# Tensor-engine schedule: codebook-row transposes taken tile by tile as gathers land, and the routed-tile bound read ahead of the routed loops

A Trainium2 kernel in raw Bass, reviewed for correctness before it was run.

## The reference

~~~python
import numpy as np
import jax
import jax.numpy as jnp
def _softmax(x, axis=-1):
    return jax.nn.softmax(x, axis=axis)
def _gelu(x):
    return jax.nn.gelu(x, approximate=True)
def _silu(x):
    return jax.nn.silu(x)
def _sigmoid(x):
    return jax.nn.sigmoid(x)
def _layernorm(x, axis=-1, eps=1e-05):
    m = jnp.mean(x, axis=axis, keepdims=True)
    v = jnp.var(x, axis=axis, keepdims=True)
    return (x - m) / jnp.sqrt(v + eps)
def _scatter_add(tgt, idx, src, axis=0):
    return tgt.at[idx].add(src)
def _segment_sum(src, seg, n):
    return jax.ops.segment_sum(src, seg, n)
kernel_name = 'mk_lm_tower_d1_tok_ids1024_r4_5ba6ae'
def setup_inputs(seed: int=0):
    np.random.seed(seed)
    _w = jnp.asarray
    def _rec_inputs():
        import jax
        import jax.numpy as jnp
        _rk = jax.random.key(seed)
        x = jax.random.randint(jax.random.fold_in(_rk, 1), (2, 1024), 0, 2048, jnp.int32)
        return x
    x = _rec_inputs()
    def _L0_tok_setup():
        import jax, jax.numpy as jnp
        import numpy as np
        CODEBOOK_SIZE = 2048
        CODEBOOK_DIM = 256
        HIDDEN_DIM = 1024
        OUT_DIM = 256
        B, M = (32, 144)
        key = jax.random.key(seed)
        k_idx, k_cb, k_w1, k_w2 = jax.random.split(key, 4)
        index = jax.random.randint(k_idx, (B, M), 0, CODEBOOK_SIZE, dtype=jnp.int32)
        codebook = CODEBOOK_DIM ** 0.5 * jax.random.normal(k_cb, (CODEBOOK_SIZE, CODEBOOK_DIM), dtype=jnp.float32)
        s1 = 1.0 / np.sqrt(CODEBOOK_DIM)
        s2 = 1.0 / np.sqrt(HIDDEN_DIM)
        W1 = s1 * jax.random.normal(k_w1, (CODEBOOK_DIM, HIDDEN_DIM), dtype=jnp.float32)
        b1 = jnp.zeros((HIDDEN_DIM,), dtype=jnp.float32)
        W2 = s2 * jax.random.normal(k_w2, (HIDDEN_DIM, OUT_DIM), dtype=jnp.float32)
        b2 = jnp.zeros((OUT_DIM,), dtype=jnp.float32)
        return {'index': index, 'codebook': codebook, 'W1': W1, 'b1': b1, 'W2': W2, 'b2': b2}
    _L0_tok_all = _L0_tok_setup()
    _L0_tok_in = {k: v for k, v in _L0_tok_all.items() if k in ('codebook', 'W1', 'b1', 'W2', 'b2')}
    del _L0_tok_all
    def _L0_attn_setup():
        import jax, jax.numpy as jnp
        import numpy as np
        from jax import lax
        L, B, S, D, H = (2, 8, 512, 256, 256)
        LOG_H0 = float(np.log(0.5))
        def _log_g(x):
            return jnp.where(x >= 0, jnp.log(jnp.where(x >= 0, x + 0.5, 1.0)), -jax.nn.softplus(-x))
        def _mingru_layer(x, Wz, bz, Wh, bh):
            k = jnp.einsum('bsd,hd->bsh', x, Wz) + bz
            log_z = -jax.nn.softplus(-k)
            log_coeffs = -jax.nn.softplus(k)
            pre_h = jnp.einsum('bsd,hd->bsh', x, Wh) + bh
            log_values = log_z + _log_g(pre_h)
            Bq = x.shape[0]
            log_coeffs = jnp.pad(log_coeffs, ((0, 0), (1, 0), (0, 0)))
            log_values = jnp.concatenate([jnp.full((Bq, 1, log_values.shape[-1]), LOG_H0, dtype=log_values.dtype), log_values], axis=1)
            a_star = jnp.cumsum(log_coeffs, axis=1)
            log_h = a_star + lax.cumlogsumexp(log_values - a_star, axis=1)
            return jnp.exp(log_h)[:, 1:]
        key = jax.random.key(seed)
        ks = jax.random.split(key, 5)
        stdv = 1.0 / np.sqrt(D)
        u = lambda k, shp: jax.random.uniform(k, shp, jnp.float32, -stdv, stdv)
        return {'x': jax.random.normal(ks[0], (B, S, D), jnp.float32), 'Wz': u(ks[1], (L, H, D)), 'bz': u(ks[2], (L, H)), 'Wh': u(ks[3], (L, H, D)), 'bh': u(ks[4], (L, H))}
    _L0_attn_all = _L0_attn_setup()
    _L0_attn_in = {k: v for k, v in _L0_attn_all.items() if k in ('Wz', 'bz', 'Wh', 'bh')}
    del _L0_attn_all
    def _L0_ffn_setup():
        import jax, jax.numpy as jnp
        import numpy as np
        HIDDEN = 256
        INTER = 1024
        N_EXPERTS = 8
        def geglu(x, w1, w2, w3):
            return jax.nn.gelu(x @ w1, approximate=False) * (x @ w2) @ w3
        key = jax.random.key(seed)
        ks = jax.random.split(key, 8)
        s = 0.02
        x = jax.random.normal(ks[0], (2, 512, HIDDEN), dtype=jnp.float32)
        w1s = jax.random.normal(ks[1], (HIDDEN, INTER), dtype=jnp.float32) * s
        w2s = jax.random.normal(ks[2], (HIDDEN, INTER), dtype=jnp.float32) * s
        w3s = jax.random.normal(ks[3], (INTER, HIDDEN), dtype=jnp.float32) * s
        W1 = jax.random.normal(ks[4], (N_EXPERTS, HIDDEN, INTER), dtype=jnp.float32) * s
        W2 = jax.random.normal(ks[5], (N_EXPERTS, HIDDEN, INTER), dtype=jnp.float32) * s
        W3 = jax.random.normal(ks[6], (N_EXPERTS, INTER, HIDDEN), dtype=jnp.float32) * s
        Wg = jax.random.normal(ks[7], (HIDDEN, N_EXPERTS), dtype=jnp.float32) * s
        return {'x': x, 'w1s': w1s, 'w2s': w2s, 'w3s': w3s, 'W1': W1, 'W2': W2, 'W3': W3, 'Wg': Wg}
    _L0_ffn_all = _L0_ffn_setup()
    _L0_ffn_in = {k: v for k, v in _L0_ffn_all.items() if k in ('w1s', 'w2s', 'w3s', 'W1', 'W2', 'W3', 'Wg')}
    del _L0_ffn_all
    return {'x': x, 'L0_tok_codebook': _L0_tok_in['codebook'], 'L0_tok_W1': _L0_tok_in['W1'], 'L0_tok_b1': _L0_tok_in['b1'], 'L0_tok_W2': _L0_tok_in['W2'], 'L0_tok_b2': _L0_tok_in['b2'], 'L0_attn_Wz': _L0_attn_in['Wz'], 'L0_attn_bz': _L0_attn_in['bz'], 'L0_attn_Wh': _L0_attn_in['Wh'], 'L0_attn_bh': _L0_attn_in['bh'], 'L0_ffn_w1s': _L0_ffn_in['w1s'], 'L0_ffn_w2s': _L0_ffn_in['w2s'], 'L0_ffn_w3s': _L0_ffn_in['w3s'], 'L0_ffn_W1': _L0_ffn_in['W1'], 'L0_ffn_W2': _L0_ffn_in['W2'], 'L0_ffn_W3': _L0_ffn_in['W3'], 'L0_ffn_Wg': _L0_ffn_in['Wg']}
def reference(x, L0_tok_codebook, L0_tok_W1, L0_tok_b1, L0_tok_W2, L0_tok_b2, L0_attn_Wz, L0_attn_bz, L0_attn_Wh, L0_attn_bh, L0_ffn_w1s, L0_ffn_w2s, L0_ffn_w3s, L0_ffn_W1, L0_ffn_W2, L0_ffn_W3, L0_ffn_Wg):
    import jax
    import jax.numpy as jnp
    def _L0_tok_ref(index, codebook, W1, b1, W2, b2):
        import jax, jax.numpy as jnp
        import numpy as np
        CODEBOOK_SIZE = 2048
        CODEBOOK_DIM = 256
        HIDDEN_DIM = 1024
        OUT_DIM = 256
        B, M = (32, 144)
        quantized = jnp.take(codebook, index, axis=0)
        h = jax.nn.gelu(jnp.einsum('bmd,dh->bmh', quantized, W1) + b1)
        rec = jnp.einsum('bmh,ho->bmo', h, W2) + b2
        return rec
    def _L0_attn_ref(x, Wz, bz, Wh, bh):
        import jax, jax.numpy as jnp
        import numpy as np
        from jax import lax
        L, B, S, D, H = (2, 8, 512, 256, 256)
        LOG_H0 = float(np.log(0.5))
        def _log_g(x):
            return jnp.where(x >= 0, jnp.log(jnp.where(x >= 0, x + 0.5, 1.0)), -jax.nn.softplus(-x))
        def _mingru_layer(x, Wz, bz, Wh, bh):
            k = jnp.einsum('bsd,hd->bsh', x, Wz) + bz
            log_z = -jax.nn.softplus(-k)
            log_coeffs = -jax.nn.softplus(k)
            pre_h = jnp.einsum('bsd,hd->bsh', x, Wh) + bh
            log_values = log_z + _log_g(pre_h)
            Bq = x.shape[0]
            log_coeffs = jnp.pad(log_coeffs, ((0, 0), (1, 0), (0, 0)))
            log_values = jnp.concatenate([jnp.full((Bq, 1, log_values.shape[-1]), LOG_H0, dtype=log_values.dtype), log_values], axis=1)
            a_star = jnp.cumsum(log_coeffs, axis=1)
            log_h = a_star + lax.cumlogsumexp(log_values - a_star, axis=1)
            return jnp.exp(log_h)[:, 1:]
        h = x
        for l in range(Wz.shape[0]):
            h = _mingru_layer(h, Wz[l], bz[l], Wh[l], bh[l])
        return h
    def _L0_ffn_ref(x, w1s, w2s, w3s, W1, W2, W3, Wg):
        import jax, jax.numpy as jnp
        import numpy as np
        HIDDEN = 256
        INTER = 1024
        N_EXPERTS = 8
        def geglu(x, w1, w2, w3):
            return jax.nn.gelu(x @ w1, approximate=False) * (x @ w2) @ w3
        B, T, C = x.shape
        xf = x.reshape(-1, C)
        shared = geglu(xf, w1s, w2s, w3s)
        logits = xf @ Wg
        idx = jnp.argmax(logits, axis=-1)
        final = jnp.zeros_like(xf)
        for e in range(N_EXPERTS):
            y = geglu(xf, W1[e], W2[e], W3[e])
            final = final + jnp.where((idx == e)[:, None], y, 0.0)
        return (shared + final).reshape(B, T, C)
    h = _L0_tok_ref(x, L0_tok_codebook, L0_tok_W1, L0_tok_b1, L0_tok_W2, L0_tok_b2)
    h = h + _L0_attn_ref(_layernorm(h, axis=-1), L0_attn_Wz, L0_attn_bz, L0_attn_Wh, L0_attn_bh)
    h = h + _L0_ffn_ref(_layernorm(h, axis=-1), L0_ffn_w1s, L0_ffn_w2s, L0_ffn_w3s, L0_ffn_W1, L0_ffn_W2, L0_ffn_W3, L0_ffn_Wg)
    return h
_drawn_inputs = setup_inputs
def setup_inputs(seed=0):
    import zlib
    import numpy as np
    out = dict(_drawn_inputs(seed))
    spreads = {'L0_tok_b1': (0.0, 0.8), 'L0_tok_b2': (0.0, 0.8)}
    factors = {'L0_attn_Wz': 8.0,
     'L0_attn_bz': 21.489,
     'L0_attn_bh': 8.0,
     'L0_ffn_w1s': 8.0,
     'L0_ffn_w2s': 8.0,
     'L0_ffn_w3s': 8.0,
     'L0_ffn_W1': 8.0,
     'L0_ffn_W2': 8.0,
     'L0_ffn_W3': 8.0,
     'L0_ffn_Wg': 8.0}
    for name, (base, spread) in spreads.items():
        noise = np.random.default_rng([zlib.crc32(name.encode()), seed]).standard_normal(out[name].shape)
        drawn = base * np.exp(spread * noise) if base else spread * noise
        out[name] = jnp.asarray(drawn.astype(out[name].dtype))
    for name, factor in factors.items():
        out[name] = (out[name] * factor).astype(out[name].dtype)
    return out
~~~

## The kernel before

This version passed the check below.

Parts that the change does not touch are left out, as marked.

~~~python
from contextlib import ExitStack
import concourse.bass as bass
from concourse import mybir
P = 128
ALU = mybir.AluOpType
ACT = mybir.ActivationFunctionType
AX = mybir.AxisListType.X
F32 = mybir.dt.float32
F32R = mybir.dt.float32r
I32 = mybir.dt.int32
U16 = mybir.dt.uint16
EPS = 1e-5
H0 = 0.5
def build(nc, idx, codebook, tok_w1, tok_b1, tok_w2, tok_b2, gru_wz, gru_bz, gru_wh, gru_bh,
          w1s, w2s, w3s, ew1, ew2, ew3, wg, out):
    TILES = idx.shape[1]
    D = codebook.shape[1]
    KD = D // P
    HID = tok_w1.shape[2]
    HC = HID // P
    NB = 512
    BT = NB // P
    BLOCKS = TILES // BT
    LAYERS = gru_wz.shape[1]
    BATCH = 2
    SB = BLOCKS // BATCH
    EXPERTS = ew1.shape[0]
    XT = TILES + EXPERTS - 1
    FRONT = TILES // 2
    PEELED = 4
    BACK = TILES - FRONT
    SURE = FRONT + TILES
    END = FRONT + XT
    SPLITS = EXPERTS + 2
    NH = HID // NB
    WCH = KD * HID
    PART = 3 * WCH
    SLOT = 2 * PART
    GW = LAYERS * KD * D
    x_sorted = nc.dram_tensor("x_sorted", [XT * P, D], F32, kind="Internal").ap()
    y_sorted = nc.dram_tensor("y_sorted", [XT * P, D], F32, kind="Internal").ap()
    with ExitStack() as ctx:
# ... lines 43 to 56 left out
        def sem(name):
            return ctx.enter_context(nc.semaphore(name))
# ... lines 59 to 64 left out
        K = 1024
# ... lines 66 to 73 left out
        RG = 3
        HF = 2
# ... lines 76 to 117 left out
        TE = TILES * EXPERTS
# ... lines 119 to 148 left out
        ps = ctx.enter_context(nc.psum_tensor("ps", [P, 8, NB], F32))
        idx_land = sem("idx_land"); small_land = sem("small_land"); b_land = sem("b_land")
        stage_land = [sem(f"stage_land{c}") for c in range(3)]
        expert_land = [sem(f"expert_land{c}") for c in range(3)]
        q_land = [sem(f"q_land{b}") for b in range(BLOCKS)]
        zeroed = sem("zeroed"); y_zeroed = sem("y_zeroed"); zero_set = sem("zero_set")
        pool_const = sem("pool_const"); dve_const = sem("dve_const")
        w1_hi = sem("w1_hi"); w1_lo = sem("w1_lo"); w2_hi = sem("w2_hi"); w2_lo = sem("w2_lo"); gru_hi = sem("gru_hi"); gru_lo = sem("gru_lo")
        qT_ps = sem("qT_ps"); qT_hi = sem("qT_hi"); qT_lo = sem("qT_lo")
        h_ps = sem("h_ps"); h_gelu = sem("h_gelu"); h_hi = sem("h_hi"); h_lo = sem("h_lo")
        rec_ps = sem("rec_ps"); rec_done = sem("rec_done"); bn_done = sem("bn_done"); mv_done = sem("mv_done")
# ... lines 160 to 165 left out
        logit_ps = sem("logit_ps"); logits_taken = sem("logits_taken"); onehot_done = sem("onehot_done"); rank_ps = sem("rank_ps"); onehot_steps = sem("onehot_steps")
        router = sem("router"); routed = sem("routed"); scattered = sem("scattered")
        x_land = sem("x_land"); x_ps = sem("x_ps"); xT_hi = sem("xT_hi"); xT_lo = sem("xT_lo")
        a_ps = sem("a_ps"); b_ps = sem("b_ps"); gelu_done = sem("gelu_done"); g_done = sem("g_done")
# ... lines 170 to 185 left out
        UNITS = len(units)
        def pair(u):
            return 2 * ((u - UNITS) % RG)
        last_unit = {(layer, b): u for u, (layer, b, hc) in enumerate(units)}
        def back_of(engine):
            engine.wait_ge(routed, 1)
            return engine.value_load(turns[0:1, END:END + 1], min_val=0, max_val=END - SURE) + SURE
        finishes = [slice(b * BT, (b + 1) * BT) for b in range(BLOCKS - 1)] + [slice(t, t + 1) for t in range(TILES - BT, TILES)]
        CHUNKS = 2 * HC
        FLIP = 3
# ... lines 196 to 201 left out
        FLIP_AFTER = HC // 2 + 1
        block = ctx.enter_context(nc.Block())
        @block.sync
        def _(sp):
# ... lines 206 to 210 left out
            sp.dma_start(wgs[:], wg).then_inc(small_land, 16)
            sp.wait_ge(q_land[0], 16 * BT)
            sp.dma_start(b2r[:], tok_b2.to_broadcast([P, D])).then_inc(small_land, 16)
            sp.dma_start(stage[:, 1, :], tok_w2.rearrange("p k n -> p (k n)")).then_inc(stage_land[1], 16)
            sp.dma_start(stage[:, 2, 0:GW], gru_wz.rearrange("p l k n -> p (l k n)")).then_inc(stage_land[2], 16)
            sp.dma_start(stage[:, 2, GW:2 * GW], gru_wh.rearrange("p l k n -> p (l k n)")).then_inc(stage_land[2], 16)
            sp.wait_ge(zero_set, 1)
            sp.wait_ge(qT_ps, 1)
            with sp.Fori(0, XT) as j:
                sp.dma_start(x_sorted[bass.ds(j * P, P), :], zero_row[:]).then_inc(zeroed, 16)
# ... lines 221 to 243 left out
            with sp.Fori(3, TILES) as j:
                sorted_rows(j)
            back = back_of(sp)
            with sp.Fori(TILES, XT) as j:
                with sp.If((back - FRONT - j) > 0):
                    sorted_rows(j)
            sp.wait_ge(x_ps, back)
            sp.dma_start(x_row[:], x_sorted[0:P, :]).then_inc(x_land, 16)
            for k in range(3):
                sp.wait_ge(y_taken, back + (k - 2))
                sp.dma_start(y_sorted[bass.ds(back * P + (k - 3 - FRONT) * P, P), :], y_row[:]).then_inc(y_stored, 16)
            out_v = out.rearrange("(t p) d -> p t d", p=P)
            for n, v in enumerate(finishes):
# ... lines 257 to 260 left out
        def _(pool):
            pool.memset(ident[:], 0.0).then_inc(pool_const, 1)
            pool.wait_ge(pool_const, 1)
            pool.affine_select(out=ident[:], in_=ident[:], compare_op=ALU.not_equal, fill=1.0, base=0,
                               pattern=[[-1, P]], channel_multiplier=1).then_inc(pool_const, 1)
            def gather(b):
                for i in range(BT):
                    pool.indirect_dma_start(
                        out=q[:, i, :], out_offset=None, in_=codebook,
                        in_offset=bass.IndirectOffsetOnAxis(ap=idx_sb[:, b * BT + i:b * BT + i + 1], axis=0),
                        bounds_check=codebook.shape[0] - 1, oob_is_err=True).then_inc(q_land[b], 16)
            pool.wait_ge(idx_land, 16)
            gather(0)
            pool.memset(zero_row[:], 0.0).then_inc(zero_set, 1)
            pool.memset(mhalf[:], -0.5).then_inc(pool_const, 1)
            pool.wait_ge(qT_ps, 2)
            gather(1)
            for c, need, parts, hi_done, lo_done in ((1, 16, w2p[:].rearrange("p a k n -> p a (k n)"), w2_hi, w2_lo),
                                                     (2, 32, gruw[:].rearrange("p a g l k n -> p a (g l k n)"), gru_hi, gru_lo)):
                pool.wait_ge(stage_land[c], need)
                pool.tensor_scalar(parts[:, 0], stage[:, c, :], 1.0, 1.0, ALU.mult, ALU.mult).then_inc(hi_done, 1)
                pool.wait_ge(hi_done, 1)
                pool.tensor_tensor(parts[:, 1], stage[:, c, :], f32(parts[:, 0]), ALU.subtract).then_inc(lo_done, 1)
            pool.memset(before[:], 1.0).then_inc(pool_const, 1)
            pool.wait_ge(pool_const, 4)
            pool.affine_select(out=before[:], in_=before[:], compare_op=ALU.is_gt, fill=0.0, base=0,
                               pattern=[[1, P]], channel_multiplier=-1).then_inc(pool_const, 1)
            pool.iota(rank8[:], [[0, TILES], [-1, EXPERTS]], base=EXPERTS, channel_multiplier=0,
                      allow_small_or_imprecise_dtypes=True).then_inc(pool_const, 1)
            pool.iota(steps[:], [[0, EXPERTS], [P, TILES]], base=0, channel_multiplier=0,
                      allow_small_or_imprecise_dtypes=True).then_inc(pool_const, 1)
            pool.iota(tile_no[:], [[1, XT], [0, EXPERTS - 1]], base=0, channel_multiplier=0,
                      allow_small_or_imprecise_dtypes=True).then_inc(pool_const, 1)
            norms = [0]
            def rstd_of(done, need, half):
                n = norms[0]
                norms[0] += 1
                pool.wait_ge(done, need)
                if n == 0:
                    pool.wait_ge(pool_const, 3)
                else:
                    pool.wait_ge(rstd_done, n)
                pool.tensor_scalar(veps[:], mv[:, half * BT:(half + 1) * BT, 1], EPS, None, ALU.add).then_inc(veps_done, 1)
                pool.wait_ge(veps_done, n + 1)
                pool.tensor_tensor(rstd[:, n * BT:(n + 1) * BT], veps[:], mhalf[:], ALU.pow).then_inc(rstd_done, 1)
            for b in range(BLOCKS):
                if b + 2 < BLOCKS:
                    pool.wait_ge(qT_ps, 2 * (b + 2))
                    gather(b + 2)
                rstd_of(mv_done, (b + 1) * BT, b % 2)
            def split(s, slot):
                for c in range(3):
                    o = slot * SLOT + c * WCH
                    hi = w_slots[:, o:o + WCH]
                    if s == 0:
                        pool.wait_ge(stage_land[c], 32 if c < 2 else 48)
                    else:
                        pool.wait_ge(expert_land[c], 16 * s)
                    pool.tensor_scalar(hi, stage[:, c, :], 1.0, 1.0, ALU.mult, ALU.mult).then_inc(split_hi, 1)
                    pool.wait_ge(split_hi, s * 3 + c + 1)
                    pool.tensor_tensor(w_slots[:, o + PART:o + PART + WCH], stage[:, c, :], f32(hi),
                                       ALU.subtract).then_inc(split_lo, 1)
                    pool.wait_ge(split_lo, s * 3 + c + 1)
                    load(s, c)
            def load(e, c):
                src = (ew1, ew2, ew3)[c]
                if isinstance(e, int):
                    pool.dma_start(stage[:, c, :], src[e]).then_inc(expert_land[c], 16)
                else:
                    pool.dma_start(stage[:, c, :], src[bass.ds(e, 1)].rearrange("a p n -> p (a n)")).then_inc(expert_land[c], 16)
            split(0, 0)
            def residual(b):
                for m in range(b * BT // 2, (b + 1) * BT // 2):
                    v = slice(2 * m, 2 * m + 2)
                    pool.wait_ge(state_rows, m + 1)
                    pool.tensor_tensor(res[:, v, :], xn2[:, v, :], res[:, v, :], ALU.add).then_inc(res_done, 1)
            for b in range(BLOCKS):
                residual(b)
                rstd_of(mv2_done, (b + 1) * BT, b % 2)
            pool.wait_ge(xl_ps, 1)
            split(1, 1)
            pool.wait_ge(placed, 1)
            pool.wait_ge(zeroed, 16 * XT)
            for t in range(TILES):
                pool.indirect_dma_start(
                    out=x_sorted, out_offset=bass.IndirectOffsetOnAxis(ap=pos[:, t:t + 1], axis=0),
                    in_=xn2[:, t, :], in_offset=None,
                    bounds_check=XT * P - 1, oob_is_err=True).then_inc(scattered, 16)
            pool.wait_ge(scattered, 16 * TILES)
            pool.wait_ge(x_ps, FRONT)
            for k in range(KD):
                pool.tensor_scalar(xbT[:, 0, k, :].rearrange("p (t n) -> p t n", n=P), xlT[:, FRONT:TILES, k, :], 1.0, 1.0,
                                   ALU.mult, ALU.mult).then_inc(xb_hi, 1)
            for k in range(KD):
                pool.wait_ge(xb_hi, k + 1)
                pool.tensor_tensor(xbT[:, 1, k, :].rearrange("p (t n) -> p t n", n=P), xlT[:, FRONT:TILES, k, :],
                                   f32(xbT[:, 0, k, :]).rearrange("p (t n) -> p t n", n=P), ALU.subtract).then_inc(xb_lo, 1)
            back = back_of(pool)
            with pool.Fori(2, EXPERTS) as e:
                for c in range(3):
                    pool.wait_ge(split_lo, e * 3 + (c + 1))
                    pool.sem_inc(pool_turn, 1)
                    load(e, c)
            for c, src in enumerate((w1s, w2s, w3s)):
                pool.wait_ge(split_lo, EXPERTS * 3 + c + 1)
                pool.dma_start(stage[:, c, :], src).then_inc(expert_land[c], 16)
            pool.wait_ge(split_lo, 3 * SPLITS)
            pool.wait_ge(y_stored, back * 16 - 16 * FRONT)
            pool.sem_inc(pool_turn, 1)
            for t in range(TILES):
                pool.indirect_dma_start(
                    out=fetched[:, t, :], out_offset=None, in_=y_sorted,
                    in_offset=bass.IndirectOffsetOnAxis(ap=pos[:, t:t + 1], axis=0),
                    bounds_check=XT * P - 1, oob_is_err=True).then_inc(fetch_land, 16)
        @block.tensor
        def _(pe):
            def q_transposes(b):
                pe.wait_ge(q_land[b], 16 * BT)
                if b == 0:
                    pe.wait_ge(pool_const, 2)
                elif b == 1:
                    pe.wait_ge(qT_lo, 2)
                else:
                    pe.wait_ge(x1_lo, 2 * (b - 1))
                for k in range(KD):
                    for i in range(BT):
                        last = pe.transpose(ps[:, flip_banks[k], i * P:(i + 1) * P], q[:, i, k * P:(k + 1) * P], ident[:])
                    last.then_inc(qT_ps, 1)
            def mlp_up(b):
                pe.wait_ge(qT_lo, 2 * (b + 1))
                for h in range(HC):
                    n = b * HC + h
                    if n == 0:
                        pe.wait_ge(w1_lo, 1)
                    if n == HC // 2:
                        pe.wait_ge(w1_lo, 2)
                    if n >= len(up_banks):
                        pe.wait_ge(h_lo, n - len(up_banks) + 1)
                    for k in range(KD):
                        cols = slice(h * P, (h + 1) * P)
                        last = mm3(pe, ps[:, up_banks[n % len(up_banks)], :], w1p[:, 0, k, cols], w1p[:, 1, k, cols],
                                   qTp[:, 0, k, :], qTp[:, 1, k, :], k == 0, k == KD - 1)
                    last.then_inc(h_ps, 1)
                    if b and h == FLIP_AFTER:
                        x_transposes(b - 1, flip_banks)
            def x_transposes(b, banks):
                pe.wait_ge(xn_done, BT * (b + 1))
                if banks == flip_banks:
                    pe.wait_ge(qT_lo, 2 * (b + 2))
                else:
                    pe.wait_ge(rec_done, TILES)
                for k in range(KD):
                    for i in range(BT):
                        last = pe.transpose(ps[:, banks[k], i * P:(i + 1) * P], xnb[:, i, k * P:(k + 1) * P], ident[:])
                    last.then_inc(xT_ps, 1)
            def mlp_down(b):
                if b == 0:
                    pe.wait_ge(w2_lo, 1)
                for i in range(BT):
                    t = b * BT + i
                    if t >= 2:
                        pe.wait_ge(rec_done, t - 1)
                    for h in range(HC):
                        if i == 0:
                            pe.wait_ge(h_lo, HC * b + h + 1)
                        cols = slice(i * P, (i + 1) * P)
                        last = mm3(pe, ps[:, rec_banks[t % 2], 0:D], hTp[:, 0, h, cols], hTp[:, 1, h, cols],
                                   w2p[:, 0, h, :], w2p[:, 1, h, :], h == 0, h == HC - 1)
                    last.then_inc(rec_ps, 1)
            q_transposes(0)
            for b in range(BLOCKS):
                mlp_up(b)
                if b + 1 < BLOCKS:
                    q_transposes(b + 1)
                mlp_down(b)
            def gru(u):
                layer, b, hc = units[u]
                cols = slice(b * NB, (b + 1) * NB)
                if layer == 0:
                    src = lambda part, k: (x1hi, x1lo)[part][:, k, cols]
                    pe.wait_ge(x1_lo, 2 * (b + 1))
                else:
                    src = lambda part, k: h0p[:, part, k, cols]
                    pe.wait_ge(h0_lo, last_unit[0, b] + 1)
                if u == 0:
                    pe.wait_ge(gru_lo, 1)
                    pe.wait_ge(x1_lo, 2 * (BLOCKS - 1))
                if u == 2:
                    pe.wait_ge(rec_done, TILES)
                if u >= RG:
                    pe.wait_ge(scanned, u - RG + 1)
                for g, done in enumerate((k_ps, p_ps)):
                    for k in range(KD):
                        w = slice(hc * P, (hc + 1) * P)
                        last = mm3(pe, ps[:, pair(u) + g, :], gruw[:, 0, g, layer, k, w], gruw[:, 1, g, layer, k, w],
                                   src(0, k), src(1, k), k == 0, k == KD - 1)
                    last.then_inc(done, 1)
                    if u == UNITS - 1 and g == 0:
                        pe.wait_ge(state_rows, BT // 2 + 1)
                        row_transposes(0)
            def state_transposes(b):
                pe.wait_ge(scanned, last_unit[1, b] + 1)
                if b == 0:
                    pe.wait_ge(x1_lo, 2 * BLOCKS)
                if b == 2:
                    pe.wait_ge(scanned, UNITS)
                for i in range(BT):
                    t = b * BT + i
                    if b in (1, 3):
                        pe.wait_ge(state_rows, t // 2 - 1)
                    for k in range(KD):
                        last = pe.transpose(ps[:, state_banks[b][i // 2], (i % 2) * D + k * P:(i % 2) * D + (k + 1) * P],
                                            h1[:, k, t * P:(t + 1) * P], ident[:])
                    if i % 2:
                        last.then_inc(h1T_ps, 1)
            def row_transposes(i):
                peeled = isinstance(i, int) and i < PEELED
                if peeled:
                    pe.wait_ge(xn2_done, i + 1)
                else:
                    pe.wait_ge(x_land, 16 * i + 16 * (1 - PEELED))
                row = xn2[:, i, :] if peeled else x_row
                for k in range(KD):
                    last = pe.transpose(ps[:, 6, k * P:(k + 1) * P], row[:, k * P:(k + 1) * P], ident[:])
                last.then_inc(x_ps, 1)
            for u in range(len(units)):
                gru(u)
                if u == KD - 1:
                    x_transposes(BLOCKS - 1, late_banks)
                b = (u - U0) // KD - 1
                if u >= U0 and (u - U0) % KD == KD - 1 and 0 <= b < 2:
                    state_transposes(b)
            def x2_transposes(b):
                pe.wait_ge(xn2_done, (b + 1) * BT)
                if b % 2:
                    pe.wait_ge(xl_act, b)
                    pe.wait_ge(xl_dve, b)
                else:
                    pe.wait_ge(gT_lo, 2 + b)
                for i in range(BT):
                    for k in range(KD):
                        at_ = (i % 2) * D + k * P
                        last = pe.transpose(ps[:, 4 + i // 2, at_:at_ + P], xn2[:, b * BT + i, k * P:(k + 1) * P], ident[:])
                last.then_inc(xl_ps, 1)
            def router_logits(half):
                pe.wait_ge(xl_act, 2 * half + 2)
                pe.wait_ge(xl_dve, 2 * half + 2)
                for t in range(TILES // 2):
                    for k in range(KD):
                        last = pe.matmul(ps[:, 6, t * EXPERTS:(t + 1) * EXPERTS], xlT[:, half * TILES // 2 + t, k, :],
                                         wgs[:, k, :], start=(k == 0), stop=(k == KD - 1))
                last.then_inc(logit_ps, 1)
            def up_half(i, slot, n):
                for w, done in enumerate((a_ps, b_ps)):
                    for k in range(KD):
                        o = w * WCH + k * HID + n * NB
                        last = mm3(pe, ps[:, 2 * n + w, :], xTp[:, 0, k, :], xTp[:, 1, k, :],
                                   w_slots[:, bass.ds(slot + o, NB)], w_slots[:, bass.ds(slot + (o + PART), NB)],
                                   k == 0, k == KD - 1)
                    last.then_inc(done, 1)
            def up(i, slot):
                pe.wait_ge(xT_lo, i + 1)
                for n in range(NH):
                    up_half(i, slot, n)
            def down(i, slot):
                for c in range(HC):
                    if c % (HC // NH) == 0:
                        pe.wait_ge(gT_lo, 2 * i + 1 + c // (HC // NH))
                    o = 2 * WCH + c * D
                    last = mm3(pe, ps[:, 7, 0:D], gTp[:, 0, c, :], gTp[:, 1, c, :],
                               w_slots[:, bass.ds(slot + o, D)], w_slots[:, bass.ds(slot + (o + PART), D)],
                               c == 0, c == HC - 1)
                last.then_inc(tile_done, 1)
            def g_transposes(i):
                for n in range(NH):
                    pe.wait_ge(g_done, 2 * i + n + 1)
                    for c in range(HC // NH):
                        j = n * (HC // NH) + c
                        last = pe.transpose(ps[:, 4 + n, c * P:(c + 1) * P], g_buf[:, j * P:(j + 1) * P], ident[:])
                    last.then_inc(gT_ps, 1)
            pe.wait_ge(split_lo, 3)
            pe.wait_ge(small_land, 80)
            for i in range(PEELED):
                pe.wait_ge(xT_lo, i + 1)
                if i >= 2:
                    router_logits(i - 2)
                if i == 0:
                    pe.wait_ge(scanned, UNITS - 2)
                up_half(i, 0, 0)
                if i == 0:
                    state_transposes(2)
                elif i < 3:
                    x2_transposes(2 * i - 2)
                else:
                    pe.wait_ge(onehot_done, 1)
                    pe.wait_ge(pool_const, 8)
                    pe.wait_ge(dve_const, 1)
                    oh = onehot[:].rearrange("p t e -> p (t e)")
                    pe.matmul(ps[:, 6, 0:TE], before[:], oh, start=True, stop=True)
                    pe.matmul(ps[:, 6, TE:2 * TE], ones[:], oh, start=True, stop=True).then_inc(rank_ps, 1)
                up_half(i, 0, 1)
                if i == 3:
                    pe.wait_ge(router, 1)
                elif i == 2:
                    pe.wait_ge(logits_taken, 1)
                row_transposes(i + 1)
                if i == 0:
                    state_transposes(3)
                elif i < 3:
                    x2_transposes(2 * i - 1)
                if i:
                    if i >= 2:
                        pe.wait_ge(y_taken, i - 1)
                    down(i - 1, 0)
                if i == 0:
                    pe.wait_ge(state_rows, TILES // 2)
                elif i < 3:
                    pe.wait_ge(xl_act, 2 * i)
                    pe.wait_ge(xl_dve, 2 * i)
                g_transposes(i)
            with pe.Fori(PEELED, FRONT) as i:
                up(i, 0)
                row_transposes(i + 1)
                pe.wait_ge(y_taken, i - 1)
                down(i - 1, 0)
                g_transposes(i)
            pe.wait_ge(routed, 1)
            def split_of(i):
                return pe.value_load(turns[0:1, bass.ds(i, 1)], min_val=0, max_val=2 * SPLITS) >> 1
            def routed_tile(i):
                here = split_of(i)
                pe.wait_ge(split_lo, here * 3 + 2)
                up(i, (here & 1) * SLOT)
                before_ = split_of(i - 1)
                row_transposes(i + 1)
                pe.wait_ge(y_taken, i - 1)
                pe.wait_ge(split_lo, before_ * 3 + 3)
                down(i - 1, (before_ & 1) * SLOT)
                g_transposes(i)
            with pe.Fori(FRONT, SURE) as i:
                routed_tile(i)
            back = back_of(pe)
            with pe.Fori(SURE, END) as i:
                with pe.If((back - i) > 0):
                    routed_tile(i)
            def back_chunk(n):
                b, h = n // HC, n % HC
                if n == 2:
                    pe.wait_ge(gT_lo, back * 2)
                if n >= FLIP:
                    pe.wait_ge(gb_lo, n - FLIP + 1)
                for w, done in enumerate((ab_ps, bb_ps)):
                    for k in range(KD):
                        o = SLOT + w * WCH + k * HID + h * P
                        cols = slice(b * NB, (b + 1) * NB)
                        last = mm3(pe, ps[:, 2 * (n % FLIP) + w, :], w_slots[:, o:o + P], w_slots[:, o + PART:o + PART + P],
                                   xbT[:, 0, k, cols], xbT[:, 1, k, cols], k == 0, k == KD - 1)
                    last.then_inc(done, 1)
            def back_rows(m):
                b, i = m // BT, m % BT
                if m == 0:
                    pe.wait_ge(xT_lo, back + 1)
                elif m == 1:
                    pe.wait_ge(y_taken, back)
                else:
                    pe.wait_ge(rows_taken, m - 1)
                for h in range(HC):
                    if i == 0:
                        pe.wait_ge(gb_lo, b * HC + h + 1)
                    o = SLOT + 2 * WCH + h * D
                    cols = slice(i * P, (i + 1) * P)
                    last = mm3(pe, ps[:, 6 + m % 2, 0:D], gb(0, b, h, cols), gb(1, b, h, cols),
                               w_slots[:, o:o + D], w_slots[:, o + PART:o + PART + D], h == 0, h == HC - 1)
                last.then_inc(rows_ps, 1)
            pe.wait_ge(split_lo, 3 * SPLITS - 1)
            pe.wait_ge(xb_lo, KD)
            for n in range(CHUNKS):
                back_chunk(n)
                if n == 1:
                    pe.wait_ge(y_taken, back - 1)
                    pe.wait_ge(split_lo, 3 * SPLITS)
                    down(back - 1, EXPERTS % 2 * SLOT)
                if rows_behind(n) is not None:
                    back_rows(rows_behind(n))
            for m in range(BT, 2 * BT):
                back_rows(m)
        @block.scalar
        def _(act):
            w1v = stage[:, 0, :].rearrange("p (k n) -> p k n", k=KD)
            act.preload_act_table(ACT.Gelu_apprx_tanh)
            act.wait_ge(stage_land[0], 16)
            for h in range(2):
                cols = slice(h * NB, (h + 1) * NB)
                act.activation(w1p[:, 0, :, cols], w1v[:, :, cols], ACT.Copy).then_inc(w1_hi, 1)
            def q_hi(b):
                for k in range(KD):
                    act.wait_ge(qT_ps, 2 * b + k + 1)
                    act.activation(qTp[:, 0, k, :], ps[:, flip_banks[k], :], ACT.Copy).then_inc(qT_hi, 1)
            def x_hi(b, banks):
                for k in range(KD):
                    act.wait_ge(xT_ps, 2 * b + k + 1)
                    act.activation(x1hi[:, k, b * NB:(b + 1) * NB], ps[:, banks[k], :], ACT.Copy).then_inc(x1_hi, 1)
            q_hi(0)
            act.wait_ge(small_land, 80)
            for b in range(BLOCKS):
                for h in range(HC):
                    n = b * HC + h
                    act.wait_ge(h_ps, n + 1)
                    act.activation(ps[:, up_banks[n % len(up_banks)], :], ps[:, up_banks[n % len(up_banks)], :], ACT.Gelu_apprx_tanh,
                                   bias=b1[:, h:h + 1]).then_inc(h_gelu, 1)
                    act.wait_ge(h_gelu, n + 1)
                    act.activation(hTp[:, 0, h, :], ps[:, up_banks[n % len(up_banks)], :], ACT.Copy).then_inc(h_hi, 1)
                    if b and h == FLIP_AFTER:
                        x_hi(b - 1, flip_banks)
                if b + 1 < BLOCKS:
                    q_hi(b + 1)
            def state_hi(u):
                _, b, hc = units[u]
                act.wait_ge(scanned, u + 1)
                act.activation(h0p[:, 0, hc, b * NB:(b + 1) * NB], h_full[:, u % HF, :], ACT.Copy).then_inc(h0_hi, 1)
            def row_hi(i):
                act.wait_ge(x_ps, i + 1)
                act.activation(xTp[:, 0, :, :].rearrange("p k n -> p (k n)"), ps[:, 6, 0:D], ACT.Copy).then_inc(xT_hi, 1)
            def state_out(b):
                for m in range(BT // 2):
                    t = b * BT + 2 * m
                    act.wait_ge(h1T_ps, t // 2 + 1)
                    act.activation(xn2[:, t:t + 2, :].rearrange("p t d -> p (t d)"), ps[:, state_banks[b][m], :],
                                   ACT.Copy).then_inc(state_rows, 1)
            act.preload_act_table(ACT.Sigmoid)
            act.wait_ge(dve_const, 1)
            for u, (layer, b, hc) in enumerate(units):
                c = layer * KD + hc
                bank = pair(u)
                if u >= U0 + 2 * KD and (u - U0) % KD == 0:
                    state_out((u - U0) // KD - 2)
                act.wait_ge(k_ps, u + 1)
                act.activation(a_gate[:, u % RG, :], ps[:, bank, :], ACT.Sigmoid, bias=nbz[:, c:c + 1],
                               scale=-1.0).then_inc(gates, 1)
                act.activation(ps[:, bank, :], ps[:, bank, :], ACT.Sigmoid, bias=bz[:, c:c + 1]).then_inc(gates, 1)
                if u == UNITS - 1:
                    row_hi(0)
                act.wait_ge(p_ps, u + 1)
                act.activation(v_gate[:, u % RG, :], ps[:, bank + 1, :], ACT.Sigmoid,
                               bias=bh[:, c:c + 1]).then_inc(gates, 1)
                if 1 <= u <= U0:
                    state_hi(u - 1)
                if u == KD - 1:
                    x_hi(BLOCKS - 1, late_banks)
            act.preload_act_table(ACT.Gelu)
            def x2T(b):
                act.wait_ge(xl_ps, b + 1)
                act.activation(xlT[:, b * BT:b * BT + 2, :, :].rearrange("p t k n -> p (t k n)"), ps[:, 4, :],
                               ACT.Copy).then_inc(xl_act, 1)
            def tile(i, between=lambda c: None):
                for n in range(NH):
                    act.wait_ge(a_ps, 2 * i + n + 1)
# ... lines 718 to 730 left out
            with act.Fori(PEELED - 1, FRONT) as i:
                tile(i)
            act.wait_ge(routed, 1)
            def routed_tile(i):
                turn = act.value_load(turns[0:1, bass.ds(i, 1)], min_val=0, max_val=2 * SPLITS)
# ... lines 736 to 743 left out
            with act.Fori(FRONT, SURE) as i:
                routed_tile(i)
            back = back_of(act)
            with act.Fori(SURE, END) as i:
                with act.If((back - i) > 0):
                    routed_tile(i)
            act.wait_ge(split_lo, 3 * SPLITS)
# ... lines 751 to 757 left out
        def _(dve):
# ... lines 759 to 980 left out
            step(dve.tensor_scalar(turns[:, END:END + 1], tiles_upto[:, EXPERTS - 1:EXPERTS], -float(TILES), None, ALU.add))
            dve.memset(stats[:, 0, 0:1], 0.0).then_inc(routed, 1)
            with dve.Fori(PEELED, FRONT) as i:
                gated(i)
# ... lines 985 to 1004 left out
            def take_routed(i, stored=None):
# ... lines 1006 to 1008 left out
                dve.tensor_copy(y_row[:], ps[:, 7, 0:D]).then_inc(y_taken, 1)
            dve.wait_ge(routed, 1)
            routed_tile(FRONT, lambda: add_shared(FRONT - 1, FRONT - 1))
            routed_tile(FRONT + 1, lambda: take_routed(FRONT))
            with dve.Fori(FRONT + 2, SURE) as i:
                routed_tile(i, lambda: take_routed(i - 1, 16 * i - 16 * (FRONT + 1)))
            back = back_of(dve)
            with dve.Fori(SURE, END) as i:
                with dve.If((back - i) > 0):
                    routed_tile(i, lambda: take_routed(i - 1, 16 * i - 16 * (FRONT + 1)))
            def back_gated(n):
# ... lines 1020 to 1035 left out
            for n in range(CHUNKS):
                back_gated(n)
                if n == 1:
                    take_routed(back - 1, back * 16 - 16 * (FRONT + 1))
                if rows_behind(n) is not None:
                    add_rows(rows_behind(n))
# ... lines 1042 to 1047 left out
def kernel(x, L0_tok_codebook, L0_tok_W1, L0_tok_b1, L0_tok_W2, L0_tok_b2, L0_attn_Wz, L0_attn_bz, L0_attn_Wh,
# ... lines 1049 to 1079 left out
    for name, a in data.items():
        a = np.ascontiguousarray(a)
        arrays[name + "_in"] = a
        args[name] = nc.dram_tensor(name + "_in", a.shape, mb.dt.from_np(a.dtype), kind="ExternalInput").ap()
    d = data["codebook"].shape[1]
    args["out"] = nc.dram_tensor("out_rows", (x.size, d), mb.dt.float32, kind="ExternalOutput").ap()
# ... lines 1086 to 1089 left out
~~~

## The change

The change starts the tensor engine earlier on each block of gathered codebook rows. Instead of waiting for all four gathers of a block, `q_transposes` walks the row tiles in order, waits for each tile's gather and transposes both of its column halves at once, signalling each bank on its last tile. It also reads the bound of the routed tiles once, before the first routed loop, so that this load no longer sits between the two routed loops and the separate wait on `routed` goes away.

~~~diff
--- before.py
+++ after.py
@@ -374,19 +374,20 @@
                     bounds_check=XT * P - 1, oob_is_err=True).then_inc(fetch_land, 16)
         @block.tensor
         def _(pe):
             def q_transposes(b):
-                pe.wait_ge(q_land[b], 16 * BT)
                 if b == 0:
                     pe.wait_ge(pool_const, 2)
                 elif b == 1:
                     pe.wait_ge(qT_lo, 2)
                 else:
                     pe.wait_ge(x1_lo, 2 * (b - 1))
-                for k in range(KD):
-                    for i in range(BT):
+                for i in range(BT):
+                    pe.wait_ge(q_land[b], 16 * (i + 1))
+                    for k in range(KD):
                         last = pe.transpose(ps[:, flip_banks[k], i * P:(i + 1) * P], q[:, i, k * P:(k + 1) * P], ident[:])
-                    last.then_inc(qT_ps, 1)
+                        if i == BT - 1:
+                            last.then_inc(qT_ps, 1)
             def mlp_up(b):
                 pe.wait_ge(qT_lo, 2 * (b + 1))
                 for h in range(HC):
                     n = b * HC + h
@@ -583,9 +584,8 @@
                 row_transposes(i + 1)
                 pe.wait_ge(y_taken, i - 1)
                 down(i - 1, 0)
                 g_transposes(i)
-            pe.wait_ge(routed, 1)
             def split_of(i):
                 return pe.value_load(turns[0:1, bass.ds(i, 1)], min_val=0, max_val=2 * SPLITS) >> 1
             def routed_tile(i):
                 here = split_of(i)
@@ -596,11 +596,11 @@
                 pe.wait_ge(y_taken, i - 1)
                 pe.wait_ge(split_lo, before_ * 3 + 3)
                 down(i - 1, (before_ & 1) * SLOT)
                 g_transposes(i)
+            back = back_of(pe)
             with pe.Fori(FRONT, SURE) as i:
                 routed_tile(i)
-            back = back_of(pe)
             with pe.Fori(SURE, END) as i:
                 with pe.If((back - i) > 0):
                     routed_tile(i)
             def back_chunk(n):
~~~

## The check

The check is the build for the chip, then a run in the instruction-level simulator with its race detector on. The run must end, and the outputs must be finite and agree with the reference within bounds. The ways it can end:

A. it passes
B. a data race: two accesses to the same memory (SBUF, PSUM or DRAM) that nothing orders, a PSUM bank conflict among them
C. a semaphore race: a wait that different increments can meet, or an increment or clear that is not ordered with a wait and can change what the wait sees
D. deadlock or hang: instructions wait on each other for ever, whether the build finds the cycle, the simulator stops, or the run times out
E. NaN or inf turns up in an output or on the way
F. wrong values: finite, but they differ from the reference by more than the check allows
G. a read of memory that was never written or still holds another tile's data, or an access out of bounds
H. the build refuses the kernel: no space, an operand or instruction that the hardware rules do not allow, or a check of the builder such as low-precision accumulation
I. the chip stops the program with an error

## The review, before the run

**Gather completion against the new transposes (highest risk).** `gather(b)` issues `BT` = 4 indirect DMAs back to back, with no wait between them. All four end in `.then_inc(q_land[b], 16)`. DMA `i` writes `q[:, i, :]`.

Before the change the tensor engine waited for `16 * BT` = 64. That is the sum of every increment the semaphore ever gets, so it can be met in only one way. Now it waits `pe.wait_ge(q_land[b], 16 * (i + 1))`, that is 16, 32, 48 and 64, while up to four DMAs are in flight on the one semaphore.

The Trainium skill's page "DMA: Bandwidth & Descriptors" says that a Pool DMA's 16 comes as +1 from each of 16 independent engines. It also says that a count shared by DMAs in flight can pass a multiple of 16 before the earlier DMA has landed.

In numbers, a count of 16 may be 16+0+0+0, or 10+6+0+0, or the whole of gather 1 before gather 0. In the last two cases the transposes of `q[:, 0, ...]` read rows that are not all there. In block 0 those bytes were never written, and in later blocks they hold the previous block's rows. Only the wait for 64 is determinate.

Nothing else orders gather 0 before gather 1. Both go through the Pool queue, but the same page states that sharing a queue does not order completion. A race detector that asks which increments satisfy a wait should object at the first wait for 16 in block 0.

The visible code elsewhere avoids this form:
- `small_land` is awaited at its full 80.
- `zeroed` is awaited at `16 * XT`.
- `scattered` is awaited at `16 * TILES`.
- `expert_land` and `stage_land` are split by chunk `c`.

The remaining doubt is whether the simulator treats DMAs of one Pool queue as completing in order.

**`qT_ps` counts.** There are still two increments per block, from (i=3, k=0) and then (i=3, k=1). Matmuls complete in program order, so the first increment covers every transpose into `flip_banks[0]` and the second covers `flip_banks[1]`. ScalarE's `2 * b + k + 1` and Pool's 2 and `2 * (b + 2)` remain right.

**Reuse of `q`.** `gather(1)` waits for `qT_ps` 2 and `gather(b + 2)` for `2 * (b + 2)`. The second increment of a block is on its last transpose, so every read of `q` is done. Safe.

**PSUM flip banks.** The guards `qT_lo` 2 and `x1_lo` `2 * (b - 1)` still stand before the first write. When ScalarE starts on bank 0 after the first increment, the tensor engine writes only bank 1. Alternating banks leaves each bank's own order of writes unchanged. Safe.

**Deadlock.** Pool issues the four gathers of a block without needing anything from a partly transposed block. All four waits are reached and 64 is the final total. Safe.

**The routed bound.** `back_of(pe)` begins with `engine.wait_ge(routed, 1)`, so removing the separate wait leaves `split_of` covered. VectorE writes `turns[:, END:END + 1]` through `step(...)` before the instruction that increments `routed`. The wait stands at the same place in the tensor stream, so no new cycle arises.

`back` must now live across `pe.Fori(FRONT, SURE)`. It already lived across `pe.Fori(SURE, END)` with the same body, and Pool holds its own `back` across a `Fori`. Register pressure and range are unchanged.

**Shapes and numerics.** Slices, operands and destinations of each transpose are the same and only their order differs. Given landed data, the values are identical.

**Least trust:** `pe.wait_ge(q_land[b], 16 * (i + 1))` for i = 0, 1, 2. Separate semaphores per gather would make those early waits sound.

Chances: A 0.27, B 0.06, C 0.61, D 0.01, E 0.01, F 0.01, G 0.02, H 0.01, I 0.00.

Forecast: C

## The result

The version failed with a semaphore race.

~~~text
SemaphoreRace: PE (I-647) waits for semaphore $109 q_land0 >= 16, which can be met by Pool (I-326) (incremented it to 16) and also by Pool (I-335) (incremented it to 64): on hardware the wait may pass after either.
~~~

## The repair

A later version passed the same check. Against the failing version:

~~~diff
--- before.py
+++ after.py
@@ -375,24 +375,23 @@
         @block.tensor
         def _(pe):
             def q_transposes(b):
                 if b == 0:
                     pe.wait_ge(pool_const, 2)
                 elif b == 1:
                     pe.wait_ge(qT_lo, 2)
                 else:
                     pe.wait_ge(x1_lo, 2 * (b - 1))
-                for i in range(BT):
-                    pe.wait_ge(q_land[b], 16 * (i + 1))
-                    for k in range(KD):
+                pe.wait_ge(q_land[b], 16 * BT)
+                for k in range(KD):
+                    for i in range(BT):
                         last = pe.transpose(ps[:, flip_banks[k], i * P:(i + 1) * P], q[:, i, k * P:(k + 1) * P], ident[:])
-                        if i == BT - 1:
-                            last.then_inc(qT_ps, 1)
+                    last.then_inc(qT_ps, 1)
             def mlp_up(b):
                 pe.wait_ge(qT_lo, 2 * (b + 1))
                 for h in range(HC):
                     n = b * HC + h
                     if n == 0:
                         pe.wait_ge(w1_lo, 1)
                     if n == HC // 2:
                         pe.wait_ge(w1_lo, 2)
                     if n >= len(up_banks):
~~~

## Why

**The lines.** `gather(b)` loops over `BT` = 4 row tiles. It issues one `pool.indirect_dma_start` per tile, each with `.then_inc(q_land[b], 16)` and no wait between them. The changed `q_transposes` waits on that one semaphore inside its tile loop: `pe.wait_ge(q_land[b], 16 * (i + 1))`, which gives 16, 32, 48 and 64.

**The arithmetic.** The tool names `q_land0 >= 16`. A threshold of 16 on the semaphore of block 0 is the trip b = 0, i = 0. Four increments of 16 reach the semaphore and end at 64.

In the run's order, Pool's I-326 took it to 16 and Pool's I-335 took it to 64. No line orders the four gathers' completions, so the increment that came last, at 64, could have come first and met the wait for 16.

The wait is meant to say that gather 0 has landed. It only says that some 16 counts have arrived. After it, the tensor engine reads `q[:, 0, k * P:(k + 1) * P]`, which gather 0 alone fills.

The old wait, `16 * BT` = 64, needs all four increments. It has one meaning whatever their order.

**The repair.** One line cures the fault: `pe.wait_ge(q_land[b], 16 * BT)`, once, before any transpose, in place of the wait per tile. It removes the ambiguity itself, because the threshold equals the sum of every increment the semaphore receives. It does not merely quiet the check. The price is the overlap the change wanted: no transpose of a block starts before its last gather is in.

The repair also puts `k` back as the outer loop and drops `if i == BT - 1:`. Neither is needed against this race. Tile-outer order with a single wait for 64 should be as sound (not run). The restored order does signal `flip_banks[0]` after that bank's four transposes, rather than near the end of the block.

The other half of the change is innocent. `back = back_of(pe)` before the first routed loop, and the removal of `pe.wait_ge(routed, 1)`, do not appear in the repair's diff. They stayed in, and that version passed.

**Keeping the early start.** One semaphore per gather, each awaited at its full 16, should make each early wait determinate (not run). Whether it fits beside the semaphores already allocated cannot be counted here, since some of the lines that allocate them are left out.

**Not settled.** The report shows only the first ambiguous wait. The waits for 32 and 48, and those of the later blocks, have the same form, but no message covers them. The report concerns what the wait permits; it does not say that a wrong value was read in this run.

## On a chip

The fault can do harm on a chip: the Trainium skill's page "DMA: Bandwidth & Descriptors" says a Pool DMA's 16 is made of separate counts from 16 engines, and reports stale partitions read on trn2 when two DMAs in flight shared a semaphore. The transposes of a tile could then read rows not yet landed: bytes not yet filled in block 0, and the previous block's rows later, since `q[:, i, :]` is reused. How often these four gathers would finish in such an order on a chip is not shown.

## The review in hindsight

The forecast was right, and the deciding step was to compare the old threshold with the new ones. The review saw that 64 "is the sum of every increment the semaphore ever gets", while 16, 32 and 48 are partial sums of four DMAs in flight. It then worked out 16 as "16+0+0+0, or 10+6+0+0, or the whole of gather 1 before gather 0". The tool's complaint is of that last kind: a later gather's increment meeting the first wait. It also named the exact wait, the first one for 16 in block 0.

The 0.27 on a pass rested on whether DMAs of one Pool queue might be taken as finishing in order. The message answers that: a wait for 16 can be met by the Pool increment that came last.

One supporting line went further than the visible code. The review says `small_land` "is awaited at its full 80", but the lines shown add only 32 to it, so the total was assumed. The conclusion does not depend on it.

## What to carry to other kernels

When a wait for a whole batch of DMAs is split into waits per piece, write down every increment the semaphore can receive. A threshold that counts some but not all of the DMAs in flight does not say which of them has landed. Issuing the DMAs in order from one queue does not order their completions, as the Trainium skill's page "DMA: Bandwidth & Descriptors" states. Waiting for the full sum, or giving each slot in flight its own semaphore, makes the wait determinate, provided that no later DMA can add to that semaphore before the wait has passed.
